# A change to a kernel

A Trainium2 kernel in Tile for eight cores. Each change is traced through the code before it is run; then its result is given, and at the end why.

## The inputs

From the reference program:

~~~python
kernel_name = 'mk_xattn_seq_d1_seqx_r8_bf12a1'
~~~

The reference program's inputs, by name, type and shape, before any split over the cores:

~~~text
x: bfloat16 [32, 128, 128]
ctx_1024: bfloat16 [32, 120, 128]
L0_xattn_sa_wq: bfloat16 [128, 128]
L0_xattn_sa_bq: bfloat16 [128]
L0_xattn_sa_wk: bfloat16 [128, 128]
L0_xattn_sa_bk: bfloat16 [128]
L0_xattn_sa_wv: bfloat16 [128, 128]
L0_xattn_sa_bv: bfloat16 [128]
L0_xattn_sa_wo: bfloat16 [128, 128]
L0_xattn_sa_bo: bfloat16 [128]
L0_xattn_ca_wq: bfloat16 [128, 128]
L0_xattn_ca_bq: bfloat16 [128]
L0_xattn_ca_wk: bfloat16 [128, 128]
L0_xattn_ca_bk: bfloat16 [128]
L0_xattn_ca_wv: bfloat16 [128, 128]
L0_xattn_ca_bv: bfloat16 [128]
L0_xattn_ca_wo: bfloat16 [128, 128]
L0_xattn_ca_bo: bfloat16 [128]
L0_xattn_ln1_g: bfloat16 [128]
L0_xattn_ln1_b: bfloat16 [128]
L0_xattn_ln2_g: bfloat16 [128]
L0_xattn_ln2_b: bfloat16 [128]
L0_xattn_ln3_g: bfloat16 [128]
L0_xattn_ln3_b: bfloat16 [128]
L0_xattn_router_w: bfloat16 [128, 8]
L0_xattn_router_b: bfloat16 [8]
L0_xattn_e_w1: bfloat16 [8, 128, 512]
L0_xattn_e_b1: bfloat16 [8, 512]
L0_xattn_e_w2: bfloat16 [8, 512, 128]
L0_xattn_e_b2: bfloat16 [8, 128]
~~~

## The kernel

This version passes the check below.

~~~python
import numpy as np
import concourse.bass as bass
from concourse import mybir
F32 = mybir.dt.float32
BF = mybir.dt.bfloat16
ACTF = mybir.ActivationFunctionType
ALU = mybir.AluOpType
AX = mybir.AxisListType
B = 4
S = 128
SE = 120
D = 128
H = 16
HD = 8
E = 8
FF = 512
NEG = -30000.0
SCALE = float(1.0 / np.sqrt(8.0))
P0 = "L0_xattn_"
def input_shard_spec():
    ax = ("core_a", "core_b", "hbm")
    return {"x": (ax, None, None), "ctx_1024": (ax, None, None)}
def _consts():
    c = np.zeros((128, 128 + 512 + 4), np.float32)
    c[:, :128] = np.eye(128)
    k = np.arange(128)[:, None]
    q = np.arange(128)[None, :]
    m = np.where(k > q, NEG, 0.0)
    c[:, 128:640] = np.tile(m, (1, 4))
    for j in range(4):
        c[:, 640 + j] = ((np.arange(128) // 8) % 4 == j)
    return c
def kernel(tc, ins, outs):
    nc = tc.nc
    out = outs[0]
    I = {k: v for k, v in ins.items()}
    w = lambda n: I[P0 + n]
    ctab = nc.inline_tensor(_consts(), name="ctab")
    with (
        tc.sbuf_pool(name="const", bufs=1) as cp,
        tc.sbuf_pool(name="work", bufs=2) as wp,
        tc.psum_pool(name="ps", bufs=2) as psS,
        tc.psum_pool(name="pm", bufs=4) as psM,
    ):
        ct = cp.tile([128, 644], F32, name="ct")
        x_sb = cp.tile([128, B, D], BF, name="x_sb")
        c_sb = cp.tile([SE, B, D], BF, name="c_sb")
        nc.sync.dma_start(out=x_sb[:], in_=I["x"].rearrange("b t d -> t b d"))
        nc.scalar.dma_start(out=ct[:], in_=ctab[:])
        W = {}
        def ldw(n, eng):
            W[n] = cp.tile([D, D], BF, name="w_" + n)
            eng.dma_start(out=W[n][:], in_=w(n)[:, :])
        V = {}
        def ldv(n, eng):
            V[n] = cp.tile([D, 1], BF, name="v_" + n)
            eng.dma_start(out=V[n][:], in_=w(n).rearrange("(d o) -> d o", o=1), allow_slow_non_contiguous=True)
        ldw("sa_wq", nc.sync)
        ldw("sa_wk", nc.scalar)
        ldv("sa_bq", nc.gpsimd)
        ldv("sa_bk", nc.gpsimd)
        ldw("sa_wv", nc.sync)
        nc.sync.dma_start(out=c_sb[:], in_=I["ctx_1024"].rearrange("b t d -> t b d"))
        ldw("ca_wk", nc.scalar)
        ldw("ca_wv", nc.sync)
        ldv("ca_bk", nc.gpsimd)
        ldw("sa_wo", nc.sync)
        ldw("ca_wq", nc.sync)
        ldw("ca_wo", nc.sync)
        for n in ("sa_bv", "ca_bq", "ca_bv", "ln1_g", "ln1_b", "ln2_g", "ln2_b"):
            ldv(n, nc.gpsimd)
        rows = {}
        for n in ("sa_bo", "ca_bo", "ln3_g", "ln3_b"):
            rows[n] = cp.tile([1, D], BF, name="r_" + n)
            nc.sync.dma_start(out=rows[n][:], in_=w(n).rearrange("(o d) -> o d", o=1))
        rb = cp.tile([1, E], BF, name="rb")
        nc.sync.dma_start(out=rb[:], in_=w("router_b").rearrange("(o d) -> o d", o=1))
        rw = cp.tile([D, E], BF, name="rw")
        nc.sync.dma_start(out=rw[:], in_=w("router_w")[:, :])
        b1r = cp.tile([32, 128], BF, name="b1r")
        nc.sync.dma_start(out=b1r[:], in_=w("e_b1").rearrange("e (c f) -> (e c) f", f=128))
        b2r = cp.tile([E, D], BF, name="b2r")
        nc.sync.dma_start(out=b2r[:], in_=w("e_b2")[:, :])
        w1 = cp.tile([D, E, FF], BF, name="w1")
        w2 = cp.tile([128, E, 4, D], BF, name="w2")
        for h in range(2):
            es = slice(h * 4, h * 4 + 4)
            nc.sync.dma_start(out=w1[:, es, :], in_=w("e_w1")[es].rearrange("e d f -> d e f"))
            nc.sync.dma_start(out=w2[:, es, :, :], in_=w("e_w2")[es].rearrange("e (c f) d -> f e c d", f=128))
        ident = cp.tile([128, 128], BF, name="ident")
        nc.vector.tensor_copy(ident[:], ct[:, 0:128])
        negm = cp.tile([128, 512], BF, name="negm")
        nc.vector.tensor_copy(negm[:], ct[:, 128:640])
        ones_r = cp.tile([1, 128], BF, name="ones_r")
        nc.vector.memset(ones_r[:], 1.0)
        nhalf = cp.tile([128, B], F32, name="nhalf")
        nc.vector.memset(nhalf[:], -0.5)
        ebase = cp.tile([128, B * E], F32, name="ebase")
        nc.vector.memset(ebase[:], float(np.e))
        b1p = psM.tile([128, 32], BF, name="b1p", tag="m")
        nc.tensor.transpose(b1p[:], b1r[:], ident[0:32, 0:32])
        b1c = cp.tile([128, 32], F32, name="b1c")
        nc.vector.tensor_copy(b1c[:], b1p[:])
        def bcast_row(n):
            ps = psM.tile([128, 128], F32, name="bcp", tag="m")
            nc.tensor.matmul(ps[:], lhsT=ones_r[:], rhs=rows[n][:], start=True, stop=True)
            t = cp.tile([128, 128], F32, name="bc_" + n)
            nc.vector.tensor_copy(t[:], ps[:])
            return t
        g3 = bcast_row("ln3_g")
        b3 = bcast_row("ln3_b")
        def bias_row(pre):
            ps = psM.tile([1, 128], F32, name="brp", tag="m")
            nc.tensor.matmul(ps[:], lhsT=V[pre + "_bv"][:], rhs=W[pre + "_wo"][:], start=True, stop=True)
            t = cp.tile([1, 128], BF, name="br_" + pre)
            nc.vector.tensor_tensor(t[:], ps[:], rows[pre + "_bo"][:], ALU.add)
            return t
        def to_T(src, n, name):
            ps = psM.tile([128, B, n], BF, name="tps", tag="m")
            for b in range(B):
                nc.tensor.transpose(ps[:, b, :], src[:, b, :], ident[0:n, 0:n])
            t = cp.tile([128, B, n], BF, name=name)
            nc.vector.tensor_copy(t[:], ps[:])
            return t
        def proj_T(wt, bias, xT, n, name):
            ps = psM.tile([128, B * n], F32, name="pps", tag="m")
            nc.tensor.matmul(ps[:], lhsT=wt[:], rhs=xT.rearrange("d b n -> d (b n)"), start=True, stop=True)
            t = cp.tile([128, B * n], BF, name=name)
            nc.vector.tensor_scalar(t[:], ps[:], bias[:], None, ALU.add)
            return t
        def mask_q(qT, name):
            t = cp.tile([128, 4, B * S], BF, name=name)
            for j in range(4):
                nc.vector.tensor_scalar(t[:, j, :], qT[:], ct[:, 640 + j : 641 + j], None, ALU.mult)
            return t
        def vproj(srcT, wt, n, name):
            t = cp.tile([n, B, H, 9], BF, name=name)
            nc.gpsimd.memset(t[:], 1.0)
            ps = psM.tile([n, B, D], F32, name="vps", tag="m")
            for b in range(B):
                nc.tensor.matmul(ps[:, b, :], lhsT=srcT[:, b, :], rhs=wt[:], start=True, stop=True)
            for b in range(B):
                nc.vector.tensor_copy(t[:, b, :, 0:8], ps[:, b, :].rearrange("p (h e) -> p h e", e=8))
            return t
        def attn_batch(b, qm, kT, va, n, causal, wo, brow, xT, y_ps):
            PT = wp.tile([n, H, S], BF, name="PT")
            for g2 in range(2):
                ps = psS.tile([n, 2, 4 * S], F32, name="sc", tag="s")
                for gg in range(2):
                    if causal:
                        nc.tensor.matmul(ps[:, gg, :], lhsT=ident[:], rhs=negm[:], start=True, stop=False)
                for gg in range(2):
                    g = g2 * 2 + gg
                    r = slice(32 * g, 32 * g + 32)
                    nc.tensor.matmul(
                        ps[:, gg, :], lhsT=kT[r, b * n : (b + 1) * n], rhs=qm[r, :, b * S : (b + 1) * S],
                        start=not causal, stop=True, tile_position=(32 * g, 0),
                    )
                nc.scalar.activation(
                    PT[:, g2 * 8 : g2 * 8 + 8, :].rearrange("p h q -> p (h q)"),
                    ps.rearrange("p g c -> p (g c)"), ACTF.Exp, scale=SCALE)
            o_ps = psM.tile([128, H, 9], F32, name="o_ps", tag="m")
            for h in range(H):
                nc.tensor.matmul(o_ps[:, h, :], lhsT=PT[:, h, :], rhs=va[:, b, h, :], start=True, stop=True)
            rz = wp.tile([128, H, 1], F32, name="rz")
            nc.vector.reciprocal(rz[:], o_ps[:, :, 8:9])
            o_sb = wp.tile([128, H, HD], BF, name="o_sb")
            nc.vector.tensor_tensor(o_sb[:], o_ps[:, :, 0:8], rz.to_broadcast([128, H, HD]), ALU.mult)
            oT_ps = psM.tile([128, 128], BF, name="oT_ps", tag="m")
            nc.tensor.transpose(oT_ps[:], o_sb.rearrange("p h e -> p (h e)"), ident[:])
            oT = wp.tile([128, 128], BF, name="oT")
            nc.vector.tensor_copy(oT[:], oT_ps[:])
            y_ps = psM.tile([128, D], F32, name="y_ps", tag="m")
            nc.tensor.matmul(y_ps[:], lhsT=xT[:, b, :], rhs=ident[:], start=True, stop=False)
            nc.tensor.matmul(y_ps[:], lhsT=ones_r[:], rhs=brow[:], start=False, stop=False)
            nc.tensor.matmul(y_ps[:], lhsT=oT[:], rhs=wo[:], start=False, stop=True)
            return y_ps
        def stats(y, name):
            st = wp.tile([128, 6], F32, name="st")
            nc.vector.bn_stats(st[:], y)
            mv = wp.tile([128, 2], F32, name="mv")
            nc.vector.bn_aggr(mv[:], st[:])
            ve = wp.tile([128, 1], F32, name="ve")
            nc.gpsimd.tensor_scalar(ve[:], mv[:, 1:2], 1e-5, None, ALU.add)
            rs = wp.tile([128, 1], F32, name="rs")
            nc.gpsimd.tensor_tensor(rs[:], ve[:], nhalf[:, 0:1], ALU.pow)
            return mv, rs
        def ln_T(y_ps, g, bb, dst):
            mv, rs = stats(y_ps[:], "l")
            n_sb = wp.tile([128, D], BF, name="n_sb")
            nc.vector.tensor_scalar(n_sb[:], y_ps[:], mv[:, 0:1], rs[:], ALU.subtract, ALU.mult)
            t_ps = psM.tile([128, 128], BF, name="nT_ps", tag="m")
            nc.tensor.transpose(t_ps[:], n_sb[:], ident[:])
            nc.vector.tensor_scalar(dst, t_ps[:], g[:], bb[:], ALU.mult, ALU.add)
        xT = to_T(x_sb, S, "xT")
        qT = proj_T(W["sa_wq"], V["sa_bq"], xT, S, "qT")
        kT = proj_T(W["sa_wk"], V["sa_bk"], xT, S, "kT")
        qm = mask_q(qT, "qm")
        va = vproj(xT, W["sa_wv"], S, "va")
        brow1 = bias_row("sa")
        x1T = cp.tile([128, B, S], BF, name="x1T")
        for b in range(B):
            y = attn_batch(b, qm, kT, va, S, True, W["sa_wo"], brow1, xT, None)
            ln_T(y, V["ln1_g"], V["ln1_b"], x1T[:, b, :])
        cT = to_T(c_sb, SE, "cT")
        k2T = proj_T(W["ca_wk"], V["ca_bk"], cT, SE, "k2T")
        va2 = vproj(cT, W["ca_wv"], SE, "va2")
        brow2 = bias_row("ca")
        q2T = cp.tile([128, B * S], BF, name="q2T")
        q2m = cp.tile([128, 4, B * S], BF, name="q2m")
        x2T = cp.tile([128, B, S], BF, name="x2T")
        for b in range(B):
            bs = slice(b * S, (b + 1) * S)
            ps = psM.tile([128, S], F32, name="q2ps", tag="m")
            nc.tensor.matmul(ps[:], lhsT=W["ca_wq"][:], rhs=x1T[:, b, :], start=True, stop=True)
            nc.vector.tensor_scalar(q2T[:, bs], ps[:], V["ca_bq"][:], None, ALU.add)
            for j in range(4):
                nc.vector.tensor_scalar(q2m[:, j, bs], q2T[:, bs], ct[:, 640 + j : 641 + j], None, ALU.mult)
            y = attn_batch(b, q2m, k2T, va2, SE, False, W["ca_wo"], brow2, x1T, None)
            ln_T(y, V["ln2_g"], V["ln2_b"], x2T[:, b, :])
        lg_ps = psM.tile([128, B, E], F32, name="lg_ps", tag="m")
        for b in range(B):
            nc.tensor.matmul(lg_ps[:, b, :], lhsT=x2T[:, b, :], rhs=rw[:], start=True, stop=False)
            nc.tensor.matmul(lg_ps[:, b, :], lhsT=ones_r[:], rhs=rb[:], start=False, stop=True)
        lg = wp.tile([128, B, E], F32, name="lg")
        nc.vector.tensor_copy(lg[:], lg_ps[:])
        m8 = wp.tile([128, B, 8], F32, name="m8")
        for b in range(B):
            nc.vector.max(m8[:, b, :], lg[:, b, :])
        sh = wp.tile([128, B, E], F32, name="sh")
        nc.vector.tensor_tensor(sh[:], lg[:], m8[:, :, 0:1].to_broadcast([128, B, E]), ALU.subtract)
        sel = wp.tile([128, B, E], F32, name="sel")
        nc.vector.tensor_tensor(sel[:], lg[:], m8[:, :, 1:2].to_broadcast([128, B, E]), ALU.is_ge)
        ex = wp.tile([128, B, E], F32, name="ex")
        eb = ebase.rearrange("p (b e) -> p b e", e=E)
        nc.gpsimd.tensor_tensor(ex[:], eb, sh[:], ALU.pow)
        zr = wp.tile([128, B, 1], F32, name="zr")
        nc.vector.tensor_reduce(zr[:], ex[:], axis=AX.X, op=ALU.add)
        rzr = wp.tile([128, B, 1], F32, name="rzr")
        nc.vector.reciprocal(rzr[:], zr[:])
        pm = wp.tile([128, B, E], F32, name="pm")
        nc.vector.scalar_tensor_tensor(pm[:], ex[:], -1.0, rzr.to_broadcast([128, B, E]), ALU.add, ALU.mult)
        e2 = wp.tile([128, B, E], F32, name="e2")
        nc.gpsimd.tensor_tensor(e2[:], eb, pm[:], ALU.pow)
        e2s = wp.tile([128, B, E], F32, name="e2s")
        nc.vector.tensor_tensor(e2s[:], e2[:], sel[:], ALU.mult)
        zz = wp.tile([128, B, 1], F32, name="zz")
        nc.vector.tensor_reduce(zz[:], e2s[:], axis=AX.X, op=ALU.add)
        rzz = wp.tile([128, B, 1], F32, name="rzz")
        nc.vector.reciprocal(rzz[:], zz[:])
        cw = wp.tile([128, B, E], F32, name="cw")
        nc.vector.tensor_tensor(cw[:], e2s[:], rzz.to_broadcast([128, B, E]), ALU.mult)
        cwb = wp.tile([128, B, E], BF, name="cwb")
        nc.vector.tensor_copy(cwb[:], cw[:])
        cT_ps = psM.tile([E, B, 128], BF, name="cT_ps", tag="m")
        for b in range(B):
            nc.tensor.transpose(cT_ps[:, b, :], cwb[:, b, :], ident[:])
        cTs = wp.tile([E, B, 128], BF, name="cTs")
        nc.vector.tensor_copy(cTs[:], cT_ps[:])
        acc = cp.tile([128, B, D], F32, name="acc")
        a_ps = psM.tile([128, B, D], F32, name="a_ps", tag="m")
        for b in range(B):
            nc.tensor.matmul(a_ps[:, b, :], lhsT=x2T[:, b, :], rhs=ident[:], start=True, stop=False)
            nc.tensor.matmul(a_ps[:, b, :], lhsT=cTs[:, b, :], rhs=b2r[:], start=False, stop=True)
        nc.vector.tensor_copy(acc[:], a_ps[:])
        for e in range(E):
            hT = wp.tile([128, 4, B * S], BF, name="hT")
            for f2 in range(2):
                h_ps = psS.tile([128, 2, B * S], F32, name="h_ps", tag="s")
                for ff in range(2):
                    f = f2 * 2 + ff
                    nc.tensor.matmul(h_ps[:, ff, :], lhsT=w1[:, e, f * 128 : (f + 1) * 128],
                                     rhs=x2T.rearrange("d b n -> d (b n)"), start=True, stop=True)
                    nc.scalar.activation(hT[:, f, :], h_ps[:, ff, :], ACTF.Gelu, bias=b1c[:, e * 4 + f : e * 4 + f + 1])
            e_ps = psM.tile([128, B, D], F32, name="e_ps", tag="m")
            for b in range(B):
                for f in range(4):
                    nc.tensor.matmul(e_ps[:, b, :], lhsT=hT[:, f, b * S : (b + 1) * S], rhs=w2[:, e, f, :],
                                     start=(f == 0), stop=(f == 3))
            for b in range(B):
                nc.vector.scalar_tensor_tensor(acc[:, b, :], e_ps[:, b, :], cw[:, b, e : e + 1], acc[:, b, :],
                                               ALU.mult, ALU.add)
        mine = cp.tile([128, B * D], BF, name="mine")
        every = cp.tile([128, 8, B * D], BF, name="every")
        for b in range(B):
            mv, rs = stats(acc[:, b, :], "f")
            t = wp.tile([128, D], F32, name="t3")
            nc.vector.scalar_tensor_tensor(t[:], acc[:, b, :], mv[:, 0:1], g3[:], ALU.subtract, ALU.mult)
            nc.vector.scalar_tensor_tensor(mine[:, b * D : (b + 1) * D], t[:], rs[:], b3[:], ALU.mult, ALU.add)
        with tc.collective(replica_groups=[list(range(8))], shared_outs=[every[:]], sems=1) as cc:
            (recv,) = cc.sems
            inc = cc.remote_dma_broadcast_einops(every[:], mine[:], remote_sem=recv, repeat="R p f -> S p R f")
            cc.wait_inc(recv, inc, acquire=[every[:]])
        nc.sync.dma_start(out=out.rearrange("(r b) t d -> t r b d", r=8), in_=every.rearrange("p r (b d) -> p r b d", b=B))
~~~

## The check

Each version is built for the chip and then run in the instruction-level simulator with its race detector on. The run must end, and the outputs must be finite and agree with the reference within bounds. A version can fail by a data race, a semaphore race, a deadlock, NaN or inf, wrong values, a read of memory that it has not written, or a refusal by the build. The simulator fills memory that was never written with NaN and refuses most reads of bytes that still belong to an earlier tile. Tile gives a tile its slot at its first write; tiles of one tag take their slots in the order in which the code first writes them, while other ready work may be reordered; a deadlock over slots is found when the kernel is built. The race detector takes semaphore waits and drains, with what follows from them, as order. Queue order serves between TensorE's matmuls and transposes, except in the row-tile case below; on another engine it does not order a compute instruction's write after an earlier compute instruction's read, whatever the distance. It also counts as data races, when nothing orders them, two engines on one PSUM bank and 32-partition quadrant, reads included; two matmuls from different row tiles of one tiling mode into one bank and quadrant; and two Pool instructions in which different Q7 cores both read or both write the same 16 partitions, the cores being counted from each operand's start partition. A wait on an engine's compute instruction covers its earlier compute instructions. Most reads of SBUF or PSUM bytes last written under another tensor's name are refused, padding included.

## Change 1, to the kernel above

~~~diff
--- before.py
+++ after.py
@@ -1,4 +1,5 @@
 import numpy as np
+import ml_dtypes
 import concourse.bass as bass
 from concourse import mybir
 F32 = mybir.dt.float32
@@ -14,65 +15,65 @@
 HD = 8
 E = 8
 FF = 512
-NEG = -30000.0
 SCALE = float(1.0 / np.sqrt(8.0))
 P0 = "L0_xattn_"
 def input_shard_spec():
     ax = ("core_a", "core_b", "hbm")
     return {"x": (ax, None, None), "ctx_1024": (ax, None, None)}
-def _consts():
-    c = np.zeros((128, 128 + 512 + 4), np.float32)
-    c[:, :128] = np.eye(128)
+def _masks():
+    c = np.zeros((128, 128 + 512), np.float32)
     k = np.arange(128)[:, None]
     q = np.arange(128)[None, :]
-    m = np.where(k > q, NEG, 0.0)
-    c[:, 128:640] = np.tile(m, (1, 4))
+    c[:, 0:128] = k <= q
     for j in range(4):
-        c[:, 640 + j] = ((np.arange(128) // 8) % 4 == j)
-    return c
+        c[:, 128 + 128 * j : 256 + 128 * j] = (((np.arange(128) // 8) % 4) == j)[:, None]
+    return c.astype(ml_dtypes.bfloat16)
 def kernel(tc, ins, outs):
     nc = tc.nc
     out = outs[0]
-    I = {k: v for k, v in ins.items()}
-    w = lambda n: I[P0 + n]
-    ctab = nc.inline_tensor(_consts(), name="ctab")
+    w = lambda n: ins[P0 + n]
+    id_d = nc.inline_tensor(np.eye(128).astype(ml_dtypes.bfloat16), name="id_d")
+    mk_d = nc.inline_tensor(_masks(), name="mk_d")
     with (
         tc.sbuf_pool(name="const", bufs=1) as cp,
-        tc.sbuf_pool(name="work", bufs=2) as wp,
+        tc.sbuf_pool(name="work", bufs=3) as wp,
         tc.psum_pool(name="ps", bufs=2) as psS,
-        tc.psum_pool(name="pm", bufs=4) as psM,
+        tc.psum_pool(name="pm", bufs=1) as psM,
     ):
-        ct = cp.tile([128, 644], F32, name="ct")
-        x_sb = cp.tile([128, B, D], BF, name="x_sb")
-        c_sb = cp.tile([SE, B, D], BF, name="c_sb")
-        nc.sync.dma_start(out=x_sb[:], in_=I["x"].rearrange("b t d -> t b d"))
-        nc.scalar.dma_start(out=ct[:], in_=ctab[:])
-        W = {}
+        W, V, rows = {}, {}, {}
         def ldw(n, eng):
             W[n] = cp.tile([D, D], BF, name="w_" + n)
             eng.dma_start(out=W[n][:], in_=w(n)[:, :])
-        V = {}
         def ldv(n, eng):
             V[n] = cp.tile([D, 1], BF, name="v_" + n)
             eng.dma_start(out=V[n][:], in_=w(n).rearrange("(d o) -> d o", o=1), allow_slow_non_contiguous=True)
+        def ldr(n, eng):
+            rows[n] = cp.tile([1, D], BF, name="r_" + n)
+            eng.dma_start(out=rows[n][:], in_=w(n).rearrange("(o d) -> o d", o=1))
+        x_sb = cp.tile([128, B, D], BF, name="x_sb")
+        c_sb = cp.tile([SE, B, D], BF, name="c_sb")
+        ident = cp.tile([128, 128], BF, name="ident")
+        mk = cp.tile([128, 640], BF, name="mk")
+        xr = ins["x"].rearrange("b t d -> t b d")
+        nc.sync.dma_start(out=x_sb[:, 0:2, :], in_=xr[:, 0:2, :])
+        nc.scalar.dma_start(out=ident[:], in_=id_d[:])
+        ldv("sa_bk", nc.gpsimd)
+        ldv("sa_bq", nc.gpsimd)
+        ldw("sa_wk", nc.scalar)
         ldw("sa_wq", nc.sync)
-        ldw("sa_wk", nc.scalar)
-        ldv("sa_bq", nc.gpsimd)
-        ldv("sa_bk", nc.gpsimd)
+        nc.sync.dma_start(out=x_sb[:, 2:4, :], in_=xr[:, 2:4, :])
+        nc.sync.dma_start(out=mk[:], in_=mk_d[:])
         ldw("sa_wv", nc.sync)
-        nc.sync.dma_start(out=c_sb[:], in_=I["ctx_1024"].rearrange("b t d -> t b d"))
-        ldw("ca_wk", nc.scalar)
+        ldw("sa_wo", nc.sync)
+        for n in ("sa_bv", "ln1_g", "ln1_b", "ca_bk", "ca_bq", "ca_bv", "ln2_g", "ln2_b"):
+            ldv(n, nc.gpsimd)
+        ldr("sa_bo", nc.sync)
+        nc.sync.dma_start(out=c_sb[:], in_=ins["ctx_1024"].rearrange("b t d -> t b d"))
+        ldw("ca_wk", nc.sync)
         ldw("ca_wv", nc.sync)
-        ldv("ca_bk", nc.gpsimd)
-        ldw("sa_wo", nc.sync)
         ldw("ca_wq", nc.sync)
         ldw("ca_wo", nc.sync)
-        for n in ("sa_bv", "ca_bq", "ca_bv", "ln1_g", "ln1_b", "ln2_g", "ln2_b"):
-            ldv(n, nc.gpsimd)
-        rows = {}
-        for n in ("sa_bo", "ca_bo", "ln3_g", "ln3_b"):
-            rows[n] = cp.tile([1, D], BF, name="r_" + n)
-            nc.sync.dma_start(out=rows[n][:], in_=w(n).rearrange("(o d) -> o d", o=1))
+        ldr("ca_bo", nc.sync)
         rb = cp.tile([1, E], BF, name="rb")
         nc.sync.dma_start(out=rb[:], in_=w("router_b").rearrange("(o d) -> o d", o=1))
         rw = cp.tile([D, E], BF, name="rw")
@@ -81,214 +82,274 @@
         nc.sync.dma_start(out=b1r[:], in_=w("e_b1").rearrange("e (c f) -> (e c) f", f=128))
         b2r = cp.tile([E, D], BF, name="b2r")
         nc.sync.dma_start(out=b2r[:], in_=w("e_b2")[:, :])
+        ldr("ln3_g", nc.sync)
+        ldr("ln3_b", nc.sync)
         w1 = cp.tile([D, E, FF], BF, name="w1")
         w2 = cp.tile([128, E, 4, D], BF, name="w2")
         for h in range(2):
             es = slice(h * 4, h * 4 + 4)
             nc.sync.dma_start(out=w1[:, es, :], in_=w("e_w1")[es].rearrange("e d f -> d e f"))
             nc.sync.dma_start(out=w2[:, es, :, :], in_=w("e_w2")[es].rearrange("e (c f) d -> f e c d", f=128))
-        ident = cp.tile([128, 128], BF, name="ident")
-        nc.vector.tensor_copy(ident[:], ct[:, 0:128])
-        negm = cp.tile([128, 512], BF, name="negm")
-        nc.vector.tensor_copy(negm[:], ct[:, 128:640])
+        one1 = cp.tile([1, 1], F32, name="one1")
+        nc.vector.memset(one1[:], 1.0)
+        scr = cp.tile([1, 1], F32, name="scr")
+        nc.scalar.activation(scr[:], one1[:], ACTF.Exp)
         ones_r = cp.tile([1, 128], BF, name="ones_r")
         nc.vector.memset(ones_r[:], 1.0)
         nhalf = cp.tile([128, B], F32, name="nhalf")
         nc.vector.memset(nhalf[:], -0.5)
-        ebase = cp.tile([128, B * E], F32, name="ebase")
-        nc.vector.memset(ebase[:], float(np.e))
-        b1p = psM.tile([128, 32], BF, name="b1p", tag="m")
+        m01 = mk[:, 0:128]
+        hm = mk[:, 128:640].rearrange("p (j q) -> p j q", j=4)
+        va = cp.tile([S, B, H, 9], BF, name="va")
+        nc.gpsimd.memset(va[:], 1.0)
+        va2 = cp.tile([SE, B, H, 9], BF, name="va2")
+        nc.gpsimd.memset(va2[:], 1.0)
+        def bias_row(pre):
+            ps = psM.tile([1, 128], F32, name="brp", tag="q")
+            nc.tensor.matmul(ps[:], lhsT=V[pre + "_bv"][:], rhs=W[pre + "_wo"][:], start=True, stop=True)
+            t = cp.tile([1, 128], BF, name="br_" + pre)
+            nc.vector.tensor_tensor(t[:], ps[:], rows[pre + "_bo"][:], ALU.add)
+            return t
+        def attn(b, qT, km, va, n, causal, wo, brow, xT):
+            PT = wp.tile([n, H, S], BF, name="PT")
+            sc = [psS.tile([n, 2, 4, S], F32, name="sc", tag="s") for _ in range(2)]
+            for j in range(4):
+                for g in range(4):
+                    r = slice(32 * g, 32 * g + 32)
+                    nc.tensor.matmul(sc[g // 2][:, g % 2, j, :], lhsT=km[r, j, b * n : (b + 1) * n], rhs=qT[r, :],
+                                     start=True, stop=True, tile_position=(32 * g, 0))
+            for g2 in range(2):
+                hs = PT[:, g2 * 8 : g2 * 8 + 8, :]
+                nc.scalar.activation(hs.rearrange("p h q -> p (h q)"), sc[g2].rearrange("p g j q -> p (g j q)"),
+                                     ACTF.Exp, scale=SCALE)
+                if causal:
+                    if g2 == 0:
+                        nc.gpsimd.affine_select(out=hs, in_=hs, pattern=[[0, 8], [1, S]], compare_op=ALU.is_ge,
+                                                fill=0.0, base=0, channel_multiplier=-1)
+                    else:
+                        nc.vector.tensor_tensor(hs, hs, m01.unsqueeze(1).to_broadcast([128, 8, S]), ALU.mult)
+            o_ps = psM.tile([128, H, 9], F32, name="o_ps", tag="o")
+            for h in range(H):
+                nc.tensor.matmul(o_ps[:, h, :], lhsT=PT[:, h, :], rhs=va[:, b, h, :], start=True, stop=True)
+            rz = wp.tile([128, H, 1], F32, name="rz")
+            nc.vector.reciprocal(rz[:], o_ps[:, :, 8:9])
+            o_sb = wp.tile([128, H, HD], BF, name="o_sb")
+            nc.vector.tensor_tensor(o_sb[:], o_ps[:, :, 0:8], rz.to_broadcast([128, H, HD]), ALU.mult)
+            oT_ps = psM.tile([128, 128], BF, name="oT_ps", tag="t")
+            nc.tensor.transpose(oT_ps[:], o_sb.rearrange("p h e -> p (h e)"), ident[:])
+            oT = wp.tile([128, 128], BF, name="oT")
+            nc.vector.tensor_copy(oT[:], oT_ps[:])
+            y_ps = psM.tile([128, D], F32, name="y_ps", tag="y")
+            nc.tensor.matmul(y_ps[:], lhsT=xT, rhs=ident[:], start=True, stop=False)
+            nc.tensor.matmul(y_ps[:], lhsT=ones_r[:], rhs=brow[:], start=False, stop=False)
+            nc.tensor.matmul(y_ps[:], lhsT=oT[:], rhs=wo[:], start=False, stop=True)
+            return y_ps
+        def ln_T(y_ps, g, bb, dst):
+            st = wp.tile([128, 6], F32, name="st")
+            nc.vector.bn_stats(st[:], y_ps[:])
+            mv = wp.tile([128, 2], F32, name="mv")
+            nc.vector.bn_aggr(mv[:], st[:])
+            ve = wp.tile([128, 1], F32, name="ve")
+            nc.gpsimd.tensor_scalar(ve[:], mv[:, 1:2], 1e-5, None, ALU.add)
+            rs = wp.tile([128, 1], F32, name="rs")
+            nc.gpsimd.tensor_tensor(rs[:], ve[:], nhalf[:, 0:1], ALU.pow)
+            n_sb = wp.tile([128, D], BF, name="n_sb")
+            nc.vector.tensor_scalar(n_sb[:], y_ps[:], mv[:, 0:1], rs[:], ALU.subtract, ALU.mult)
+            t_ps = psM.tile([128, 128], BF, name="nT_ps", tag="t")
+            nc.tensor.transpose(t_ps[:], n_sb[:], ident[:])
+            nc.vector.tensor_scalar(dst, t_ps[:], g[:], bb[:], ALU.mult, ALU.add)
+        xT = cp.tile([128, B, S], BF, name="xT")
+        kT = cp.tile([128, B, S], BF, name="kT")
+        qT = cp.tile([128, B, S], BF, name="qT")
+        km = cp.tile([128, 4, B * S], BF, name="km")
+        for hf in range(2):
+            bs = slice(2 * hf, 2 * hf + 2)
+            tp = psM.tile([128, 2, S], BF, name="xtp", tag="t")
+            for i in range(2):
+                nc.tensor.transpose(tp[:, i, :], x_sb[:, 2 * hf + i, :], ident[:])
+            nc.scalar.copy(xT[:, bs, :], tp[:])
+            kp = psM.tile([128, 2, S], F32, name="kp", tag="q")
+            nc.tensor.matmul(kp[:], lhsT=W["sa_wk"][:], rhs=xT[:, bs, :], start=True, stop=True)
+            nc.scalar.activation(kT[:, bs, :], kp[:], ACTF.Identity, bias=V["sa_bk"][:])
+            qp = psM.tile([128, 2, S], F32, name="qp", tag="y")
+            nc.tensor.matmul(qp[:], lhsT=W["sa_wq"][:], rhs=xT[:, bs, :], start=True, stop=True)
+            nc.vector.tensor_scalar(qT[:, bs, :], qp[:], V["sa_bq"][:], None, ALU.add)
+            for i in range(2):
+                b = 2 * hf + i
+                nc.vector.tensor_tensor(km[:, :, b * S : (b + 1) * S], kT[:, b, :].unsqueeze(1).to_broadcast([128, 4, S]),
+                                        hm, ALU.mult)
+        vp = psM.tile([S, B, D], F32, name="vp", tag="o")
+        for b in range(B):
+            nc.tensor.matmul(vp[:, b, :], lhsT=xT[:, b, :], rhs=W["sa_wv"][:], start=True, stop=True)
+        for b in range(B):
+            nc.vector.tensor_copy(va[:, b, :, 0:8], vp[:, b, :].rearrange("p (h e) -> p h e", e=8))
+        brow1 = bias_row("sa")
+        x1T = cp.tile([128, B, S], BF, name="x1T")
+        for b in range(2):
+            y = attn(b, qT[:, b, :], km, va, S, True, W["sa_wo"], brow1, xT[:, b, :])
+            ln_T(y, V["ln1_g"], V["ln1_b"], x1T[:, b, :])
+        cT = cp.tile([128, B, SE], BF, name="cT")
+        tp = psM.tile([128, B, SE], BF, name="ctp", tag="q")
+        for b in range(B):
+            nc.tensor.transpose(tp[:, b, :], c_sb[:, b, :], ident[0:SE, 0:SE])
+        nc.vector.tensor_copy(cT[:], tp[:])
+        k2T = cp.tile([128, B * SE], BF, name="k2T")
+        kp = psM.tile([128, B * SE], F32, name="k2p", tag="q")
+        nc.tensor.matmul(kp[:], lhsT=W["ca_wk"][:], rhs=cT.rearrange("d b n -> d (b n)"), start=True, stop=True)
+        nc.vector.tensor_scalar(k2T[:], kp[:], V["ca_bk"][:], None, ALU.add)
+        km2 = cp.tile([128, 4, B * SE], BF, name="km2")
+        for j in range(4):
+            nc.vector.tensor_scalar(km2[:, j, :], k2T[:], hmf[:, j : j + 1], None, ALU.mult) if False else \
+                nc.vector.tensor_tensor(km2[:, j, :].rearrange("p (b n) -> p b n", b=B),
+                                        k2T.rearrange("p (b n) -> p b n", b=B),
+                                        hm[:, j : j + 1, 0:SE].to_broadcast([128, B, SE]), ALU.mult)
+        vp = psM.tile([SE, B, D], F32, name="v2p", tag="q")
+        for b in range(B):
+            nc.tensor.matmul(vp[:, b, :], lhsT=cT[:, b, :], rhs=W["ca_wv"][:], start=True, stop=True)
+        nc.vector.tensor_copy(va2[:, :, :, 0:8], vp.rearrange("p b (h e) -> p b h e", e=8))
+        brow2 = bias_row("ca")
+        for b in range(2, 4):
+            y = attn(b, qT[:, b, :], km, va, S, True, W["sa_wo"], brow1, xT[:, b, :])
+            ln_T(y, V["ln1_g"], V["ln1_b"], x1T[:, b, :])
+        x2T = cp.tile([128, B, S], BF, name="x2T")
+        for b in range(B):
+            ps = psM.tile([128, S], F32, name="q2ps", tag="q")
+            nc.tensor.matmul(ps[:], lhsT=W["ca_wq"][:], rhs=x1T[:, b, :], start=True, stop=True)
+            q2T = wp.tile([128, S], BF, name="q2T")
+            nc.vector.tensor_scalar(q2T[:], ps[:], V["ca_bq"][:], None, ALU.add)
+            y = attn(b, q2T, km2, va2, SE, False, W["ca_wo"], brow2, x1T[:, b, :])
+            ln_T(y, V["ln2_g"], V["ln2_b"], x2T[:, b, :])
+        b1p = psM.tile([128, 32], BF, name="b1p", tag="q")
         nc.tensor.transpose(b1p[:], b1r[:], ident[0:32, 0:32])
         b1c = cp.tile([128, 32], F32, name="b1c")
         nc.vector.tensor_copy(b1c[:], b1p[:])
         def bcast_row(n):
-            ps = psM.tile([128, 128], F32, name="bcp", tag="m")
+            ps = psM.tile([128, 128], F32, name="bcp", tag="q")
             nc.tensor.matmul(ps[:], lhsT=ones_r[:], rhs=rows[n][:], start=True, stop=True)
             t = cp.tile([128, 128], F32, name="bc_" + n)
             nc.vector.tensor_copy(t[:], ps[:])
             return t
         g3 = bcast_row("ln3_g")
         b3 = bcast_row("ln3_b")
-        def bias_row(pre):
-            ps = psM.tile([1, 128], F32, name="brp", tag="m")
-            nc.tensor.matmul(ps[:], lhsT=V[pre + "_bv"][:], rhs=W[pre + "_wo"][:], start=True, stop=True)
-            t = cp.tile([1, 128], BF, name="br_" + pre)
-            nc.vector.tensor_tensor(t[:], ps[:], rows[pre + "_bo"][:], ALU.add)
-            return t
-        def to_T(src, n, name):
-            ps = psM.tile([128, B, n], BF, name="tps", tag="m")
-            for b in range(B):
-                nc.tensor.transpose(ps[:, b, :], src[:, b, :], ident[0:n, 0:n])
-            t = cp.tile([128, B, n], BF, name=name)
-            nc.vector.tensor_copy(t[:], ps[:])
-            return t
-        def proj_T(wt, bias, xT, n, name):
-            ps = psM.tile([128, B * n], F32, name="pps", tag="m")
-            nc.tensor.matmul(ps[:], lhsT=wt[:], rhs=xT.rearrange("d b n -> d (b n)"), start=True, stop=True)
-            t = cp.tile([128, B * n], BF, name=name)
-            nc.vector.tensor_scalar(t[:], ps[:], bias[:], None, ALU.add)
-            return t
-        def mask_q(qT, name):
-            t = cp.tile([128, 4, B * S], BF, name=name)
-            for j in range(4):
-                nc.vector.tensor_scalar(t[:, j, :], qT[:], ct[:, 640 + j : 641 + j], None, ALU.mult)
-            return t
-        def vproj(srcT, wt, n, name):
-            t = cp.tile([n, B, H, 9], BF, name=name)
-            nc.gpsimd.memset(t[:], 1.0)
-            ps = psM.tile([n, B, D], F32, name="vps", tag="m")
-            for b in range(B):
-                nc.tensor.matmul(ps[:, b, :], lhsT=srcT[:, b, :], rhs=wt[:], start=True, stop=True)
-            for b in range(B):
-                nc.vector.tensor_copy(t[:, b, :, 0:8], ps[:, b, :].rearrange("p (h e) -> p h e", e=8))
-            return t
-        def attn_batch(b, qm, kT, va, n, causal, wo, brow, xT, y_ps):
-            PT = wp.tile([n, H, S], BF, name="PT")
-            for g2 in range(2):
-                ps = psS.tile([n, 2, 4 * S], F32, name="sc", tag="s")
-                for gg in range(2):
-                    if causal:
-                        nc.tensor.matmul(ps[:, gg, :], lhsT=ident[:], rhs=negm[:], start=True, stop=False)
-                for gg in range(2):
-                    g = g2 * 2 + gg
-                    r = slice(32 * g, 32 * g + 32)
-                    nc.tensor.matmul(
-                        ps[:, gg, :], lhsT=kT[r, b * n : (b + 1) * n], rhs=qm[r, :, b * S : (b + 1) * S],
-                        start=not causal, stop=True, tile_position=(32 * g, 0),
-                    )
-                nc.scalar.activation(
-                    PT[:, g2 * 8 : g2 * 8 + 8, :].rearrange("p h q -> p (h q)"),
-                    ps.rearrange("p g c -> p (g c)"), ACTF.Exp, scale=SCALE)
-            o_ps = psM.tile([128, H, 9], F32, name="o_ps", tag="m")
-            for h in range(H):
-                nc.tensor.matmul(o_ps[:, h, :], lhsT=PT[:, h, :], rhs=va[:, b, h, :], start=True, stop=True)
-            rz = wp.tile([128, H, 1], F32, name="rz")
-            nc.vector.reciprocal(rz[:], o_ps[:, :, 8:9])
-            o_sb = wp.tile([128, H, HD], BF, name="o_sb")
-            nc.vector.tensor_tensor(o_sb[:], o_ps[:, :, 0:8], rz.to_broadcast([128, H, HD]), ALU.mult)
-            oT_ps = psM.tile([128, 128], BF, name="oT_ps", tag="m")
-            nc.tensor.transpose(oT_ps[:], o_sb.rearrange("p h e -> p (h e)"), ident[:])
-            oT = wp.tile([128, 128], BF, name="oT")
-            nc.vector.tensor_copy(oT[:], oT_ps[:])
-            y_ps = psM.tile([128, D], F32, name="y_ps", tag="m")
-            nc.tensor.matmul(y_ps[:], lhsT=xT[:, b, :], rhs=ident[:], start=True, stop=False)
-            nc.tensor.matmul(y_ps[:], lhsT=ones_r[:], rhs=brow[:], start=False, stop=False)
-            nc.tensor.matmul(y_ps[:], lhsT=oT[:], rhs=wo[:], start=False, stop=True)
-            return y_ps
-        def stats(y, name):
-            st = wp.tile([128, 6], F32, name="st")
-            nc.vector.bn_stats(st[:], y)
-            mv = wp.tile([128, 2], F32, name="mv")
-            nc.vector.bn_aggr(mv[:], st[:])
-            ve = wp.tile([128, 1], F32, name="ve")
-            nc.gpsimd.tensor_scalar(ve[:], mv[:, 1:2], 1e-5, None, ALU.add)
-            rs = wp.tile([128, 1], F32, name="rs")
-            nc.gpsimd.tensor_tensor(rs[:], ve[:], nhalf[:, 0:1], ALU.pow)
-            return mv, rs
-        def ln_T(y_ps, g, bb, dst):
-            mv, rs = stats(y_ps[:], "l")
-            n_sb = wp.tile([128, D], BF, name="n_sb")
-            nc.vector.tensor_scalar(n_sb[:], y_ps[:], mv[:, 0:1], rs[:], ALU.subtract, ALU.mult)
-            t_ps = psM.tile([128, 128], BF, name="nT_ps", tag="m")
-            nc.tensor.transpose(t_ps[:], n_sb[:], ident[:])
-            nc.vector.tensor_scalar(dst, t_ps[:], g[:], bb[:], ALU.mult, ALU.add)
-        xT = to_T(x_sb, S, "xT")
-        qT = proj_T(W["sa_wq"], V["sa_bq"], xT, S, "qT")
-        kT = proj_T(W["sa_wk"], V["sa_bk"], xT, S, "kT")
-        qm = mask_q(qT, "qm")
-        va = vproj(xT, W["sa_wv"], S, "va")
-        brow1 = bias_row("sa")
-        x1T = cp.tile([128, B, S], BF, name="x1T")
-        for b in range(B):
-            y = attn_batch(b, qm, kT, va, S, True, W["sa_wo"], brow1, xT, None)
-            ln_T(y, V["ln1_g"], V["ln1_b"], x1T[:, b, :])
-        cT = to_T(c_sb, SE, "cT")
-        k2T = proj_T(W["ca_wk"], V["ca_bk"], cT, SE, "k2T")
-        va2 = vproj(cT, W["ca_wv"], SE, "va2")
-        brow2 = bias_row("ca")
-        q2T = cp.tile([128, B * S], BF, name="q2T")
-        q2m = cp.tile([128, 4, B * S], BF, name="q2m")
-        x2T = cp.tile([128, B, S], BF, name="x2T")
-        for b in range(B):
-            bs = slice(b * S, (b + 1) * S)
-            ps = psM.tile([128, S], F32, name="q2ps", tag="m")
-            nc.tensor.matmul(ps[:], lhsT=W["ca_wq"][:], rhs=x1T[:, b, :], start=True, stop=True)
-            nc.vector.tensor_scalar(q2T[:, bs], ps[:], V["ca_bq"][:], None, ALU.add)
-            for j in range(4):
-                nc.vector.tensor_scalar(q2m[:, j, bs], q2T[:, bs], ct[:, 640 + j : 641 + j], None, ALU.mult)
-            y = attn_batch(b, q2m, k2T, va2, SE, False, W["ca_wo"], brow2, x1T, None)
-            ln_T(y, V["ln2_g"], V["ln2_b"], x2T[:, b, :])
-        lg_ps = psM.tile([128, B, E], F32, name="lg_ps", tag="m")
-        for b in range(B):
-            nc.tensor.matmul(lg_ps[:, b, :], lhsT=x2T[:, b, :], rhs=rw[:], start=True, stop=False)
-            nc.tensor.matmul(lg_ps[:, b, :], lhsT=ones_r[:], rhs=rb[:], start=False, stop=True)
-        lg = wp.tile([128, B, E], F32, name="lg")
-        nc.vector.tensor_copy(lg[:], lg_ps[:])
-        m8 = wp.tile([128, B, 8], F32, name="m8")
-        for b in range(B):
-            nc.vector.max(m8[:, b, :], lg[:, b, :])
-        sh = wp.tile([128, B, E], F32, name="sh")
-        nc.vector.tensor_tensor(sh[:], lg[:], m8[:, :, 0:1].to_broadcast([128, B, E]), ALU.subtract)
-        sel = wp.tile([128, B, E], F32, name="sel")
-        nc.vector.tensor_tensor(sel[:], lg[:], m8[:, :, 1:2].to_broadcast([128, B, E]), ALU.is_ge)
-        ex = wp.tile([128, B, E], F32, name="ex")
-        eb = ebase.rearrange("p (b e) -> p b e", e=E)
-        nc.gpsimd.tensor_tensor(ex[:], eb, sh[:], ALU.pow)
-        zr = wp.tile([128, B, 1], F32, name="zr")
-        nc.vector.tensor_reduce(zr[:], ex[:], axis=AX.X, op=ALU.add)
-        rzr = wp.tile([128, B, 1], F32, name="rzr")
-        nc.vector.reciprocal(rzr[:], zr[:])
-        pm = wp.tile([128, B, E], F32, name="pm")
-        nc.vector.scalar_tensor_tensor(pm[:], ex[:], -1.0, rzr.to_broadcast([128, B, E]), ALU.add, ALU.mult)
-        e2 = wp.tile([128, B, E], F32, name="e2")
-        nc.gpsimd.tensor_tensor(e2[:], eb, pm[:], ALU.pow)
-        e2s = wp.tile([128, B, E], F32, name="e2s")
-        nc.vector.tensor_tensor(e2s[:], e2[:], sel[:], ALU.mult)
-        zz = wp.tile([128, B, 1], F32, name="zz")
-        nc.vector.tensor_reduce(zz[:], e2s[:], axis=AX.X, op=ALU.add)
-        rzz = wp.tile([128, B, 1], F32, name="rzz")
-        nc.vector.reciprocal(rzz[:], zz[:])
-        cw = wp.tile([128, B, E], F32, name="cw")
-        nc.vector.tensor_tensor(cw[:], e2s[:], rzz.to_broadcast([128, B, E]), ALU.mult)
-        cwb = wp.tile([128, B, E], BF, name="cwb")
-        nc.vector.tensor_copy(cwb[:], cw[:])
-        cT_ps = psM.tile([E, B, 128], BF, name="cT_ps", tag="m")
-        for b in range(B):
-            nc.tensor.transpose(cT_ps[:, b, :], cwb[:, b, :], ident[:])
-        cTs = wp.tile([E, B, 128], BF, name="cTs")
-        nc.vector.tensor_copy(cTs[:], cT_ps[:])
+        x2f = x2T.rearrange("d b (n) -> d (b n)")
+        def tk(src, i):
+            return src[:, (i // 2) * 256 + (i % 2) : (i // 2) * 256 + 256 : 2]
         acc = cp.tile([128, B, D], F32, name="acc")
-        a_ps = psM.tile([128, B, D], F32, name="a_ps", tag="m")
-        for b in range(B):
-            nc.tensor.matmul(a_ps[:, b, :], lhsT=x2T[:, b, :], rhs=ident[:], start=True, stop=False)
-            nc.tensor.matmul(a_ps[:, b, :], lhsT=cTs[:, b, :], rhs=b2r[:], start=False, stop=True)
-        nc.vector.tensor_copy(acc[:], a_ps[:])
-        for e in range(E):
-            hT = wp.tile([128, 4, B * S], BF, name="hT")
-            for f2 in range(2):
-                h_ps = psS.tile([128, 2, B * S], F32, name="h_ps", tag="s")
-                for ff in range(2):
-                    f = f2 * 2 + ff
+        cw = cp.tile([128, B, E], F32, name="cw")
+        def router(hf):
+            s0 = 2 * hf
+            lg_ps = psM.tile([128, 2, E], F32, name="lg_ps", tag="q")
+            for i in range(2):
+                nc.tensor.matmul(lg_ps[:, i, :], lhsT=tk(x2f, s0 + i), rhs=rw[:], start=True, stop=False)
+                nc.tensor.matmul(lg_ps[:, i, :], lhsT=ones_r[:], rhs=rb[:], start=False, stop=True)
+            lg = wp.tile([128, 2, E], F32, name="lg")
+            nc.vector.tensor_copy(lg[:], lg_ps[:])
+            m8 = wp.tile([128, 2, 8], F32, name="m8")
+            for i in range(2):
+                nc.vector.max(m8[:, i, :], lg[:, i, :])
+            bc = [128, 2, E]
+            sh = wp.tile(bc, F32, name="sh")
+            nc.vector.tensor_tensor(sh[:], lg[:], m8[:, :, 0:1].to_broadcast(bc), ALU.subtract)
+            sel = wp.tile(bc, F32, name="sel")
+            nc.vector.tensor_tensor(sel[:], lg[:], m8[:, :, 1:2].to_broadcast(bc), ALU.is_ge)
+            th = wp.tile(bc, F32, name="th")
+            nc.scalar.activation(th[:], sh[:], ACTF.Tanh, scale=0.5)
+            den = wp.tile(bc, F32, name="den")
+            nc.vector.tensor_scalar(den[:], th[:], -1.0, 1.0, ALU.mult, ALU.add)
+            rden = wp.tile(bc, F32, name="rden")
+            nc.vector.reciprocal(rden[:], den[:])
+            ex = wp.tile(bc, F32, name="ex")
+            nc.vector.scalar_tensor_tensor(ex[:], th[:], 1.0, rden[:], ALU.add, ALU.mult)
+            zr = wp.tile([128, 2, 1], F32, name="zr")
+            nc.vector.tensor_reduce(zr[:], ex[:], axis=AX.X, op=ALU.add)
+            rzr = wp.tile([128, 2, 1], F32, name="rzr")
+            nc.vector.reciprocal(rzr[:], zr[:])
+            pm = wp.tile(bc, F32, name="pm")
+            nc.vector.scalar_tensor_tensor(pm[:], ex[:], -1.0, rzr.to_broadcast(bc), ALU.add, ALU.mult)
+            t2 = wp.tile(bc, F32, name="t2")
+            nc.scalar.activation(t2[:], pm[:], ACTF.Tanh, scale=0.5)
+            den2 = wp.tile(bc, F32, name="den2")
+            nc.vector.tensor_scalar(den2[:], t2[:], -1.0, 1.0, ALU.mult, ALU.add)
+            rden2 = wp.tile(bc, F32, name="rden2")
+            nc.vector.reciprocal(rden2[:], den2[:])
+            e2 = wp.tile(bc, F32, name="e2")
+            nc.vector.scalar_tensor_tensor(e2[:], t2[:], 1.0, rden2[:], ALU.add, ALU.mult)
+            e2s = wp.tile(bc, F32, name="e2s")
+            nc.vector.tensor_tensor(e2s[:], e2[:], sel[:], ALU.mult)
+            zz = wp.tile([128, 2, 1], F32, name="zz")
+            nc.vector.tensor_reduce(zz[:], e2s[:], axis=AX.X, op=ALU.add)
+            rzz = wp.tile([128, 2, 1], F32, name="rzz")
+            nc.vector.reciprocal(rzz[:], zz[:])
+            nc.vector.tensor_tensor(cw[:, s0 : s0 + 2, :], e2s[:], rzz.to_broadcast(bc), ALU.mult)
+            cwb = wp.tile(bc, BF, name="cwb")
+            nc.vector.tensor_copy(cwb[:], cw[:, s0 : s0 + 2, :])
+            cT_ps = psM.tile([E, 2, 128], BF, name="cT_ps", tag="q")
+            for i in range(2):
+                nc.tensor.transpose(cT_ps[:, i, :], cwb[:, i, :], ident[:])
+            cTs = wp.tile([E, 2, 128], BF, name="cTs")
+            nc.vector.tensor_copy(cTs[:], cT_ps[:])
+            a_ps = psM.tile([128, 2, D], F32, name="a_ps", tag="t")
+            for i in range(2):
+                nc.tensor.matmul(a_ps[:, i, :], lhsT=tk(x2f, s0 + i), rhs=ident[:], start=True, stop=False)
+                nc.tensor.matmul(a_ps[:, i, :], lhsT=cTs[:, i, :], rhs=b2r[:], start=False, stop=True)
+            nc.vector.tensor_copy(acc[:, s0 : s0 + 2, :], a_ps[:])
+        mine = cp.tile([128, B, D], BF, name="mine")
+        cnt = [0]
+        def item(e, s0, ns):
+            nt = ns * 128
+            hT = wp.tile([128, 4, nt], BF, name="hT")
+            fpt = 1024 // nt
+            for f2 in range(4 // fpt):
+                h_ps = psS.tile([128, fpt, nt], F32, name="h_ps", tag="s")
+                for ff in range(fpt):
+                    f = f2 * fpt + ff
                     nc.tensor.matmul(h_ps[:, ff, :], lhsT=w1[:, e, f * 128 : (f + 1) * 128],
-                                     rhs=x2T.rearrange("d b n -> d (b n)"), start=True, stop=True)
+                                     rhs=x2f[:, s0 * 128 : s0 * 128 + nt], start=True, stop=True)
                     nc.scalar.activation(hT[:, f, :], h_ps[:, ff, :], ACTF.Gelu, bias=b1c[:, e * 4 + f : e * 4 + f + 1])
-            e_ps = psM.tile([128, B, D], F32, name="e_ps", tag="m")
-            for b in range(B):
+            e_ps = psM.tile([128, ns, D], F32, name="e_ps", tag="oy"[cnt[0] % 2])
+            cnt[0] += 1
+            for i in range(ns):
                 for f in range(4):
-                    nc.tensor.matmul(e_ps[:, b, :], lhsT=hT[:, f, b * S : (b + 1) * S], rhs=w2[:, e, f, :],
+                    nc.tensor.matmul(e_ps[:, i, :], lhsT=tk(hT[:, f, :], i), rhs=w2[:, e, f, :],
                                      start=(f == 0), stop=(f == 3))
-            for b in range(B):
-                nc.vector.scalar_tensor_tensor(acc[:, b, :], e_ps[:, b, :], cw[:, b, e : e + 1], acc[:, b, :],
-                                               ALU.mult, ALU.add)
-        mine = cp.tile([128, B * D], BF, name="mine")
-        every = cp.tile([128, 8, B * D], BF, name="every")
-        for b in range(B):
-            mv, rs = stats(acc[:, b, :], "f")
-            t = wp.tile([128, D], F32, name="t3")
-            nc.vector.scalar_tensor_tensor(t[:], acc[:, b, :], mv[:, 0:1], g3[:], ALU.subtract, ALU.mult)
-            nc.vector.scalar_tensor_tensor(mine[:, b * D : (b + 1) * D], t[:], rs[:], b3[:], ALU.mult, ALU.add)
-        with tc.collective(replica_groups=[list(range(8))], shared_outs=[every[:]], sems=1) as cc:
-            (recv,) = cc.sems
-            inc = cc.remote_dma_broadcast_einops(every[:], mine[:], remote_sem=recv, repeat="R p f -> S p R f")
-            cc.wait_inc(recv, inc, acquire=[every[:]])
-        nc.sync.dma_start(out=out.rearrange("(r b) t d -> t r b d", r=8), in_=every.rearrange("p r (b d) -> p r b d", b=B))
+            for i in range(ns):
+                a = acc[:, s0 + i, :]
+                nc.vector.scalar_tensor_tensor(a, e_ps[:, i, :], cw[:, s0 + i, e : e + 1], a, ALU.mult, ALU.add)
+        def ln3(hf):
+            s0 = 2 * hf
+            mv = wp.tile([128, 2, 2], F32, name="mv3")
+            for i in range(2):
+                st = wp.tile([128, 6], F32, name="st3")
+                nc.vector.bn_stats(st[:], acc[:, s0 + i, :])
+                nc.vector.bn_aggr(mv[:, i, :], st[:])
+            ve = wp.tile([128, 2, 1], F32, name="ve3")
+            nc.gpsimd.tensor_scalar(ve[:], mv[:, :, 1:2], 1e-5, None, ALU.add)
+            rs = wp.tile([128, 2, 1], F32, name="rs3")
+            nc.gpsimd.tensor_tensor(rs[:], ve[:], nhalf[:, 0:2].unsqueeze(2), ALU.pow)
+            for i in range(2):
+                t = wp.tile([128, D], F32, name="t3")
+                nc.vector.scalar_tensor_tensor(t[:], acc[:, s0 + i, :], mv[:, i, 0:1], g3[:], ALU.subtract, ALU.mult)
+                nc.vector.scalar_tensor_tensor(mine[:, s0 + i, :], t[:], rs[:, i, :], b3[:], ALU.mult, ALU.add)
+        every = [cp.tile([128, 8, 2 * D], BF, name="every%d" % h) for h in range(2)]
+        def send(hf):
+            m = mine[:, 2 * hf : 2 * hf + 2, :].rearrange("p i d -> p (i d)")
+            with tc.collective(replica_groups=[list(range(8))], shared_outs=[every[hf][:]], sems=1) as cc:
+                (recv,) = cc.sems
+                inc = cc.remote_dma_broadcast_einops(every[hf][:], m, remote_sem=recv, repeat="R p f -> S p R f")
+                cc.wait_inc(recv, inc, acquire=[every[hf][:]])
+            o = out.rearrange("(r c b) (q i) d -> c b q r (i d)", r=8, c=2, b=2, i=2)
+            for b in range(2):
+                nc.sync.dma_start(out=o[hf, b], in_=every[hf][b * 64 : b * 64 + 64])
+        items = [(0, 0, 2), (1, 0, 2)] + [(e, 0, 4) for e in range(2, 8)] + [(0, 2, 2), (1, 2, 2)]
+        item(0, 0, 2)
+        router(0)
+        item(1, 0, 2)
+        router(1)
+        for e in range(2, 8):
+            item(e, 0, 4)
+        ln3(0)
+        send(0)
+        item(0, 2, 2)
+        item(1, 2, 2)
+        ln3(1)
+        send(1)
~~~

### Trace

1. The diff in order.
   - Constants: `_consts` becomes `_masks`, a bf16 table of a 0/1 causal mask (128 columns) and four head masks (512 columns). `NEG` goes, and the identity arrives as its own bf16 table.
   - Pools: `work` has 3 bufs. `psM` has 1 buf with tags q, o, t, y instead of one tag m with 4.
   - Loads: reordered; x comes in two halves, with `ident` and `mk` loaded directly.
   - Setup: an early Exp on `one1`; `ebase` is removed; `va` and `va2` are memset early.
   - Attention: K is masked in place of Q, scores go to two `sc` tiles, and causality is applied after Exp by `affine_select` (g2 = 0) and a multiply (g2 = 1).
   - Projections run in halves, partly on ScalarE. Context work sits between self-attention batches 1 and 2.
   - Router: becomes `router(hf)` with Tanh in place of `pow`; it now writes `acc` and `cw`.
   - Experts: `item(e, s0, ns)` with token stride 2. The tail has `ln3`, two `every` tiles, two sends and a new call order.

2. PSUM space. `sc` is `[n, 2, 4, S]` F32: 1024 words, 4 KiB, 2 banks. Two bufs take 4 banks. Tags q, o, t, y take one bank each: the widest, `vp` and `e_ps` at ns = 4, hold 512 words, 2 KiB. `h_ps` is `[128, fpt, nt]` with fpt·nt = 1024, again 2 banks. The total is 8 of 8.

3. Do score matmuls of different row tiles meet in one bank? The write is `sc[g // 2][:, g % 2, j, :]` with `tile_position=(32 * g, 0)`. For g = 0 it is bank 0 of the first tile, g = 1 bank 1 of it, g = 2 and 3 the banks of the second tile. All four j of one g stay in that g's bank at columns 128j. The Trainium skill's PSUM page says different row tiles may not write one bank × quadrant at once; each row tile here has its own bank. `start=True` on each j clears bits over the bank, but no group accumulates afterwards, so no sum is lost.

4. Are head indices right? h = 8·g2 + 4·(g % 2) + j = 4g + j. Group g holds partitions 32g to 32g+31, and mask j keeps `(p // 8) % 4 == j`, so head 4g + j keeps its own 8 rows. Masking K instead of Q gives the same product.

5. Is the causal mask right? `affine_select` evaluates q − k with pattern `[[0, 8], [1, S]]` and multiplier −1, and keeps values ≥ 0. `m01` is `k <= q`. Both zero k > q after Exp, so the ones column in `va` sums only kept terms. The two operate on disjoint halves of PT in SBUF, legal for both engines.

6. Can the single-buffer tags deadlock? One `attn` plus `ln_T` first writes o, t, y, t. `o_ps` ends at `o_sb`, `oT_ps` at `oT`, `y_ps` at `n_sb`, then `nT_ps` takes t. None of these reads needs a later tile of its own tag. The q tag is used by short-lived tiles: kp, brp, ctp, k2p, v2p, q2ps, each read before the next. No cycle appears.

7. Does the name `hmf` fail? It stands in the true arm of `... if False else ...`, which Python never evaluates. The other arm runs with `hm[:, j : j + 1, 0:SE]`, broadcast to `[128, 4, 120]`, matching `km2[:, j, :]` of 480. Closed. The bf16 bias on the Identity activation is a `[128, 1]` SBUF pointer; the Trainium skill does not state its dtype rule plainly, so some doubt remains.

8. Token stride. `tk` gives columns 256·(i // 2) + i % 2, step 2: 128 columns for i = 0 to 3. Partition q of slot i in half c is flat token 256c + 2q + i, so q = 64b + q'. The output view `(r c b) (q i) d -> c b q r (i d)` with `every[hf][b * 64 : b * 64 + 64]` restores that: `[64, 8, 256]` on both sides. Indices agree.

9. Who writes `acc` and `cw` before their first read? In the old code `cw` came from the router and `acc` from `nc.vector.tensor_copy(acc[:], a_ps[:])`, both before the expert loop. In the new code the only initial writes are inside `router`: `nc.vector.tensor_tensor(cw[:, s0 : s0 + 2, :], ...)` and `nc.vector.tensor_copy(acc[:, s0 : s0 + 2, :], a_ps[:])`. The printed tail is:
   `item(0, 0, 2)`
   `router(0)`
   `item(1, 0, 2)`
   `router(1)`.
   These functions emit instructions when called; nothing defers the update. Trip e = 0, s0 = 0, ns = 2: hT is filled, `e_ps` takes tag o (cnt 0), then `a = acc[:, s0 + i, :]` and `scalar_tensor_tensor(a, e_ps[:, i, :], cw[:, s0 + i, e : e + 1], a, ALU.mult, ALU.add)`. For i = 0 this reads `cw[:, 0, 0:1]` and `acc[:, 0, :]`; for i = 1, slot 1. No earlier line writes either tile: both are only declared by `cp.tile` just above `router`.

10. Could dependency tracking move `router(0)` ahead? Dependencies follow emission order: the router's writes to the same bytes come later, so they are ordered behind these reads, not before. The read is therefore of unwritten bytes on every schedule; `cw` does not even have a first write to give it a slot at that point. If execution went on, the bytes would be NaN, and `router(0)` would then overwrite `acc[:, 0:2, :]`, dropping expert 0's share for the first half.

11. Remaining trips. `item(1, 0, 2)` follows `router(0)` and finds both written. Items e = 2 to 7 with ns = 4 follow `router(1)`. The late `item(0, 2, 2)` and `item(1, 2, 2)` precede `ln3(1)`. Only the first item is misplaced. `ln3` reads `g3`, `b3` and `nhalf[:, 0:2]`, all written earlier. The two collectives have separate `every` tiles and each its own semaphore.

12. Weighing. The misplaced `item(0, 0, 2)` is certain on every schedule: its accumulate reads `cw` and `acc` before any write. This is forecast as a read of never-written memory; NaN on the way or a lost expert term would be only the later consequence. The bf16 bias is a lesser doubt.

Verdict before the run: it reads memory that it has not written, or goes out of bounds (chance of passing: 4 in 100).

### Result

The version read memory that it had not written, or went out of bounds.

~~~text
concourse.bass_interp.WorkerFailure: Worker process crashed during simulation: 1 (exit code 1), 2 (exit code 1), 3 (exit code 1), 4 (exit code 1), 5 (exit code 1), 6 (exit code 1), 7 (exit code 1), 8 (exit code 1)
Worker 1 raised RuntimeError: Attempt to read data for sbuf tensor acc_794 (id: 134) accessed memory that's uninitialized
(The other workers' errors are in this exception's `raised`, and on stderr.)
~~~

## Trying a fix

Steps 9 and 10 found it. The message's `acc_794` is the const tile `acc`: the tail's `item(0, 0, 2)` adds into slots 0 and 1 before `router(0)` writes them, and reads `cw` equally early. The repair must supply both writes first; swapping these two calls does it.

~~~diff
--- before.py
+++ after.py
@@ -342,6 +342,6 @@
                 nc.sync.dma_start(out=o[hf, b], in_=every[hf][b * 64 : b * 64 + 64])
         items = [(0, 0, 2), (1, 0, 2)] + [(e, 0, 4) for e in range(2, 8)] + [(0, 2, 2), (1, 2, 2)]
+        router(0)
         item(0, 0, 2)
-        router(0)
         item(1, 0, 2)
         router(1)
~~~

With `router(0)` first, slots 0 and 1 of `acc` and `cw` hold their seed and weights before expert 0 adds its share, and the later items find all four slots written. The swap adds no tile: the router uses PSUM tags q and t, the item s and o, so the total stays at 8 banks and no slot cycle appears. What remains is a fault in the later items, the strided output or the two sends, which the stopped run may have hidden. Chance of passing: 86 in 100.

The patched version passed the check.

The run confirms the swap in the simulator; the patched version was not run on a chip. It cures the fault: `acc` and `cw` get their values before expert 0 adds. It gives up only the first item's place ahead of the router. The forecast's "the later items find all four slots written" is false for `item(1, 0, 2)`: it precedes `router(1)`, but needs only slots 0 and 1.

## Why change 1 failed

The deciding rule, that never-written bytes may as a rule not be read, comes from the check and the message. The kernel before the change computed `cw` and copied `a_ps` into `acc` ahead of its expert loop, which protected the same accumulate.

A chip would be harmed too (not run): by the code's order, stale bytes would enter the sum, and `router(0)` would then overwrite `acc`, dropping expert 0's share for slots 0 and 1.

The trace in hindsight. The forecast was right. Step 9 decided it, with step 10 showing that scheduling cannot rescue the order. One list is incomplete: step 6 says "each read before the next" for the q tag but lists only kp, brp, ctp, k2p, v2p and q2ps; `b1p`, `bcp`, `lg_ps` and `cT_ps` also carry tag q. Each of those is likewise read before the next q write, so its finding stands. The patched version keeps the bf16 bias and the dead `hmf` arm of step 7, and it passed, so neither is a fault in the simulator.

To carry over. When a change moves a tile's initial write into a helper function, follow the order in which the helpers are called and check that the bytes are written before their first read; an accumulate is such a read.
